# A change to a kernel

A Trainium2 kernel in Tile for eight cores. Each change is traced through the code before it is run; then its result is given, and at the end why.

## The inputs

From the reference program:

~~~python
kernel_name = 'mk_conv_preact_d2_conv_nchw64_d5a6e7'
~~~

The reference program's inputs, by name, type and shape, before any split over the cores:

~~~text
x: bfloat16 [8, 64, 256, 256]
L0_conv_w_LL: bfloat16 [64, 64]
L0_conv_b_LL: bfloat16 [64]
L0_conv_w_LH: bfloat16 [64, 64]
L0_conv_b_LH: bfloat16 [64]
L0_conv_w_HL: bfloat16 [64, 64]
L0_conv_b_HL: bfloat16 [64]
L0_conv_w_HH: bfloat16 [64, 64]
L0_conv_b_HH: bfloat16 [64]
L1_conv_weights1: bfloat16 [64, 64, 32, 32]
L1_conv_weights2: bfloat16 [64, 64, 32, 32]
~~~

## The kernel

This version passes the check below.

~~~python
import math
import ml_dtypes
import numpy as np
from concourse import bass, mybir
from concourse.libnrt import ArmIdentity
from concourse.kernels.custom_comms.operand import get_peer_info
_CORES = ("core_a", "core_b", "hbm")
_RANK_ARM = {a.logical: a for a in (ArmIdentity(k, n=128) for k in range(128))}
BF = mybir.dt.bfloat16
F32 = mybir.dt.float32
ALU = mybir.AluOpType
ACT = mybir.ActivationFunctionType
NB = 8
XR = 6
def input_shard_spec():
    return {
        "x": (None, None, _CORES, None),
        "L1_conv_weights1": (None, None, None, _CORES),
        "L1_conv_weights2": (None, None, None, _CORES),
    }
def _tables():
    n = np.arange(256)
    end = (n == 0) | (n == 255)
    eps_n = np.where(end, 1.0, 2.0)
    low = np.arange(32)
    kk = np.concatenate([low, 224 + low])
    eps_k = np.where((kk == 0) | (kk == 255), 1.0, 2.0)
    cos_l = np.cos(np.pi * n[:, None] * low[None, :] / 255.0)
    cos_k = np.cos(np.pi * n[:, None] * kk[None, :] / 255.0)
    dwf = eps_n[:, None] * cos_l
    dw = np.stack([dwf, dwf[n ^ 1]], 1).reshape(2, 128, 64).transpose(1, 0, 2)
    dh = (eps_n[:, None] * cos_k).reshape(128, 2, 64)
    ck = (cos_k * eps_k[None, :]).T.reshape(2, 2, 16, 128, 2).transpose(1, 0, 2, 4, 3)
    cl = (cos_l * np.where(low == 0, 1.0, 2.0)[None, :]).T
    bf = ml_dtypes.bfloat16
    sgn = np.array([1.0, -1.0])
    mix = np.zeros((2, 64, 2, 2, 2, 64), np.float32)
    bc = np.zeros((4, 2, 2), np.float32)
    for s2 in range(2):
        for a in range(2):
            for eh in range(2):
                for ew in range(2):
                    mix[s2, :, a, eh, ew, :] = 0.25 * sgn[s2 * eh] * sgn[a * ew] * np.eye(64)
                    bc[2 * a + s2, eh, ew] = 0.5 * sgn[s2 * eh] * sgn[a * ew]
    w1 = np.zeros((128, 774), np.float32)
    w1[:, 0:512] = mix.reshape(128, 512)
    w1[:, 512:640] = np.eye(128)
    w1[:4, 640:644] = bc.reshape(4, 4)
    w2 = np.zeros((128, 640), np.float32)
    w1[:, 646:774] = dw.reshape(128, 128)
    w2[:, 0:128] = dh.reshape(128, 128)
    w2[:64, 128:384] = ck.reshape(64, 256)
    w2[:32, 384:640] = cl
    f = np.zeros((128, 260), np.float32)
    p = np.arange(128)
    f[:, 0:128] = ((p[:, None] % 64) // 2 == (p[None, :] % 64) // 2)
    for q in range(128):
        if q % 32 < 16:
            f[q, 128 + q % 2] = 1.0 / 32.0
            f[q, 130 + q % 2] = 1.0 / (32.0 * 4096.0)
    same = (p[:, None] % 64) == (p[None, :] % 64)
    f[:, 132:260] = 255.0 * 255.0 * same * np.where((p[:, None] >= 64) & (p[None, :] >= 64), -1.0, 1.0)
    dc = np.zeros((8, 128, 2), np.float32)
    dc[0, :, 1] = 1.0
    dc[0, :64, 0] = 510.0 * 510.0
    return w1.astype(bf), w2.astype(bf), f, dc
def kernel(tc, ins, outs):
    nc = tc.nc
    out = outs[0]
    x = ins["x"]
    pid = nc.partition_id()
    t_w1, t_w2, t_f, t_dc = _tables()
    d_w1 = nc.inline_tensor(t_w1, name="tab_w1")
    d_w2 = nc.inline_tensor(t_w2, name="tab_w2")
    d_f = nc.inline_tensor(t_f, name="tab_f")
    d_dc = nc.inline_tensor(t_dc, name="tab_dc")
    with (
        tc.tile_pool(name="cst", bufs=1) as cst,
        tc.tile_pool(name="wk", bufs=2) as wk,
        tc.tile_pool(name="one", bufs=1) as one,
        tc.tile_pool(name="pb", bufs=2, space=bass.MemoryType.PSUM) as pb,
        tc.tile_pool(name="ps", bufs=2, space=bass.MemoryType.PSUM) as ps,
    ):
        w1t = cst.tile([128, 774], BF, name="w1t")
        w2t = cst.tile([128, 640], BF, name="w2t")
        fc = cst.tile([128, 260], F32, name="fc")
        dcm = cst.tile([128, 2], F32, name="dcm")
        wl1 = cst.tile([128, 64, 128], BF, name="wl1")
        wm = cst.tile([128, 2, 128], F32, name="wm")
        wsum = cst.tile([128, 128], F32, name="wsum")
        bconst = cst.tile([128, 2], F32, name="bconst")
        wn = cst.tile([128, 2, 64], BF, name="wn")
        eps_t = cst.tile([128, 1], F32, name="eps_t")
        b4 = cst.tile([4, 64], BF, name="b4")
        csrc = cst.tile([1, 64], BF, name="csrc")
        cdst = cst.tile([8, NB, 64], BF, name="cdst")
        xb = [cst.tile([128, 16, 256], BF, name=f"xb{i}") for i in range(XR)]
        slots_d = cst.tile([128, 3, 4096], BF, name="slots_d")
        slots_x = [cst.tile([128, 4, 4096], BF, name=f"slots_x{i}") for i in range(2)]
        sg = [cst.tile([16, 4, 128], F32, name=f"sg{i}") for i in range(2)]
        yr = [cst.tile([128, 4, 2, 64], BF, name=f"yr{i}") for i in range(4)]
        gall = [cst.tile([128, 16, 2, 64], BF, name=f"gall{i}") for i in range(3)]
        tz = [cst.tile([128, 64, 2, 2], BF, name=f"tz{i}") for i in range(2)]
        acc = [cst.tile([128, 2, 8], F32, name=f"acc{i}") for i in range(2)]
        mix = w1t[:, 0:512].rearrange("p (a e f) -> p a e f", a=2, e=2)
        idb = w1t[:, 512:640]
        bcf = w1t[0:4, 640:644].rearrange("p (h d) -> p h d", h=2)
        dw = w1t[:, 646:774].rearrange("p (c l) -> p c l", c=2)
        dh = w2t[:, 0:128].rearrange("p (d k) -> p d k", d=2)
        ck = w2t[0:64, 128:384].rearrange("p (d u) -> p d u", d=2)
        cl = w2t[:, 384:640]
        gm = fc[:, 0:128]
        wmode = wl1
        def load_x(b, n=1):
            t = xb[b % XR]
            s = 16 // n
            for j in range(n):
                for d in range(2):
                    nc.sync.dma_start(
                        out=t[64 * d : 64 * d + 64, s * j : s * j + s],
                        in_=x[b].rearrange("c (u d) w -> d c u w", d=2)[d][:, s * j : s * j + s],
                    )
        nc.gpsimd.memset(eps_t[:], 1e-5)
        warm = cst.tile([128, 1], F32, name="warm")
        nc.scalar.activation(out=warm[:], in_=eps_t[:], func=ACT.Sqrt)
        load_x(0, 2)
        for s, nm in enumerate("LL LH HL HH".split()):
            nc.gpsimd.dma_start(out=wn[64 * (s % 2) : 64 * (s % 2) + 64, s // 2], in_=ins["L0_conv_w_" + nm][:, :])
            nc.gpsimd.dma_start(out=b4[s : s + 1, :], in_=ins["L0_conv_b_" + nm][:].rearrange("(p o) -> p o", p=1))
        nc.gpsimd.dma_start(out=dcm[:], in_=d_dc[bass.ds(pid, 1), :, :].rearrange("r p o -> p (r o)"))
        nc.sync.dma_start(out=fc[:], in_=d_f[:, :])
        nc.sync.dma_start(out=w1t[:], in_=d_w1[:, :])
        load_x(1, 2)
        nc.sync.dma_start(out=w2t[:], in_=d_w2[:, :])
        def behind(ap):
            nc.sync.keepalive_nop([nc.sync.lower_ap(ap)])
        raw = [xb[XR - 2], xb[XR - 1]]
        prev = w2t[:]
        for o in range(2):
            for h, nm in enumerate(("L1_conv_weights1", "L1_conv_weights2")):
                behind(prev)
                prev = raw[o][64 * h : 64 * h + 64]
                nc.sync.dma_start(out=prev, in_=ins[nm][:, 32 * o : 32 * o + 32].rearrange("i o k l -> i o (k l)"))
        for b in range(2, 3):
            for d in range(2):
                behind(prev)
                prev = xb[b][64 * d : 64 * d + 64]
                nc.sync.dma_start(out=prev, in_=x[b].rearrange("c (u d) w -> d c u w", d=2)[d])
        for i in range(2):
            nc.gpsimd.memset(tz[i][:], 0.0)
            nc.gpsimd.memset(acc[i][:], 0.0)
        nc.gpsimd.memset(csrc[:], 0.0)
        for i in range(3):
            nc.vector.memset(gall[i][:], 0.0)
        recv = [t[:] for t in (slots_d, *slots_x, *sg, *yr, *gall, cdst)]
        with (
            tc.collective(replica_groups=[list(range(8))], shared_outs=recv, sems=10 * NB) as cc,
            tc.manual_schedule(engines={mybir.EngineType.PE, mybir.EngineType.DVE, mybir.EngineType.Activation, mybir.EngineType.Pool, mybir.EngineType.SP}),
        ):
            e1, e2, ey, e3, ec, ls, pd0, pd1, px0, px1 = (cc.sems[i * NB : (i + 1) * NB] for i in range(10))
            flight = []
            spec, corr, xts, st6, st1, st2, aw, mrs, biases, pdct, fs, fts, grp, tps, fin = ({} for _ in range(15))
            def stats_send(st, b, which, sem):
                pst = ps.tile([128, 512], F32, name="sm")
                nc.tensor.matmul(pst[0:2, 0:128], lhsT=st[:], rhs=gm, start=True, stop=True)
                so = wk.tile([2, 128], F32, name=f"so{which}")
                nc.vector.tensor_copy(out=so[:], in_=pst[0:2, 0:128])
                dst = sg[which][:, b % 4, :]
                n = cc.remote_dma_broadcast_einops(dst, so[:], remote_sem=sem, repeat="R p f -> S (R p) f")
                cc.wait_inc(sem, n, acquire=[dst])
            def busy(dst, n):
                for _ in range(n):
                    nc.tensor.matmul(dst, lhsT=idb, rhs=w1t[:, 0:512], start=True, stop=True)
            got = {}
            def stats_recv(*what):
                pst = ps.tile([128, 512], F32, name="sm")
                n = len(what)
                ms = wk.tile([128, n, 2], F32, name=f"ms{n}", bufs=3)
                r = wk.tile([128, n], F32, name=f"r{n}", bufs=3)
                for i, (b, which) in enumerate(what):
                    sel = fc[0:16, 128 + 2 * which : 130 + 2 * which]
                    nc.tensor.matmul(pst[:, 2 * i : 2 * i + 2], lhsT=sg[which][:, b % 4, :], rhs=sel, start=True, stop=True)
                    got[b, which] = (ms[:, i, 0:1], r[:, i : i + 1])
                nc.vector.tensor_copy(out=ms[:].rearrange("p n s -> p (n s)"), in_=pst[:, 0 : 2 * n])
                nc.vector.tensor_tensor(out=r[:], in0=ms[:, :, 0], in1=ms[:, :, 0], op=ALU.mult)
                nc.vector.tensor_tensor(out=r[:], in0=r[:], in1=ms[:, :, 1], op=ALU.min)
                nc.vector.tensor_tensor(out=r[:], in0=ms[:, :, 1], in1=r[:], op=ALU.subtract)
                nc.scalar.activation(out=r[:], in_=r[:], func=ACT.Sqrt, bias=eps_t[:], scale=1.0)
                def finish():
                    nc.vector.reciprocal(out=r[:], in_=r[:])
                return finish
            def T(b, i):
                if b >= NB:
                    return
                t = xb[b % XR]
                uh, wc = divmod(i, 2)
                if i == 0:
                    spec[b] = wk.tile([128, 2, 4, 8, 16], BF, name="spec", bufs=3)
                xt = one.tile([128, 8, 128], BF, name="xt", bufs=4)
                xts[b, i] = xt
                pt = tps[b, i] = pb.tile([128, 8, 128], BF, name="pt")
                for u in range(8):
                    nc.tensor.transpose(pt[:, u], t[:, 8 * uh + u, 128 * wc : 128 * wc + 128], idb)
            def Tc(b, i):
                if b >= NB:
                    return
                xt, pt = xts[b, i], tps.pop((b, i))
                if i % 2 and b:
                    nc.vector.tensor_copy(out=xt[:], in_=pt[:])
                else:
                    nc.scalar.copy(out=xt[:], in_=pt[:])
            def D(b, uh):
                if b >= NB:
                    return
                sp = spec[b]
                pd_ = ps.tile([128, 512], F32, name="sm")
                pv = pd_[:].rearrange("p (u f) -> p u f", u=8)
                for u in range(8):
                    for wc in range(2):
                        nc.tensor.matmul(pv[:, u], lhsT=xts[b, 2 * uh + wc][:, u, :], rhs=dw[:, wc], start=wc == 0, stop=wc == 1)
                for i in range(2):
                    nc.scalar.copy(
                        out=sp[:, i, :, :, 8 * uh : 8 * uh + 8],
                        in_=pd_[:].rearrange("p (u t s j) -> p t j s u", u=8, t=2, s=8)[:, i])
            def bn(b, n=1):
                if b >= NB:
                    return
                t = xb[b % XR]
                if b not in st6:
                    st6[b] = (wk.tile([128, 8, 6], F32, name="st6"), [])
                tile, seen = st6[b]
                for _ in range(n):
                    i = len(seen)
                    seen.append(i)
                    nc.vector.bn_stats(out=tile[:, i, :], in_=t[:, 2 * i : 2 * i + 2, :].rearrange("p u w -> p (u w)"))
            def aggr(b):
                if b >= NB:
                    return
                tile, seen = st6[b]
                assert len(seen) == 8
                st = st1[b] = wk.tile([128, 2], F32, name="st1")
                nc.vector.bn_aggr(out=st[:], in_=tile[:].rearrange("p a b -> p (a b)"))
                nc.vector.scalar_tensor_tensor(out=st[:, 1:2], in0=st[:, 0:1], scalar=st[:, 0:1], in1=st[:, 1:2], op0=ALU.mult, op1=ALU.add)
            def E1(b):
                if b < NB:
                    stats_send(st1[b], b, 0, e1[b])
            def prep_weights():
                pst = ps.tile([128, 512], F32, name="sm")
                pw = pst[:, 0:256].rearrange("p (e h o) -> p e h o", e=2, h=2)
                for dy in range(2):
                    for eh in range(2):
                        for a in range(2):
                            nc.tensor.matmul(pw[64 * dy : 64 * dy + 64, :, eh ^ dy, :], lhsT=wn[:, a, :], rhs=mix[:, a, eh, :], start=a == 0, stop=a == 1)
                for h in range(2):
                    nc.tensor.matmul(pst[64 * h : 64 * h + 64, 256:258], lhsT=b4[:], rhs=bcf[:, h, :], start=True, stop=True)
                nc.scalar.copy(out=wm[:].rearrange("p a b -> p (a b)"), in_=pst[:, 0:256])
                nc.scalar.copy(out=bconst[:], in_=pst[:, 256:258])
                nc.gpsimd.tensor_tensor(out=wsum[:], in0=wm[:, 0], in1=wm[:, 1], op=ALU.add)
            def scale(b):
                mean, r = got[b, 0]
                a = aw[b] = wk.tile([128, 2, 128], BF, name="a")
                nc.vector.tensor_scalar(out=a[:], in0=wm[:], scalar1=r, scalar2=None, op0=ALU.mult)
                mr = mrs[b] = wk.tile([128, 1], F32, name="mr")
                nc.vector.tensor_tensor(out=mr[:], in0=mean, in1=r, op=ALU.mult)
            def shift(b):
                if b >= NB:
                    return
                pst = ps.tile([128, 512], F32, name="sm")
                nc.tensor.matmul(pst[:, 0:1], lhsT=wsum[:], rhs=mrs[b][:], start=True, stop=True)
                bias = biases[b] = wk.tile([128, 2], F32, name="bias")
                nc.vector.tensor_scalar(out=bias[:], in0=bconst[:], scalar1=pst[:, 0:1], scalar2=None, op0=ALU.subtract)
            def G(b, g):
                if b >= NB:
                    return
                a, t = aw[b], xb[b % XR]
                xv = t[:, 4 * g : 4 * g + 4, :].rearrange("p u (v d) -> p d u v", d=2)
                bigs = grp[b, g] = [pb.tile([128, 512], F32, name="big", bufs=4) for _ in range(2)]
                for dx in range(2):
                    for k in range(2):
                        nc.tensor.matmul(bigs[dx][:], lhsT=a[:, dx ^ k, :], rhs=xv[:, k], start=k == 0, stop=(k == 1 and dx == 0))
                    if dx:
                        nc.tensor.matmul(bigs[dx][:], lhsT=idb, rhs=xv[:, dx], start=False, stop=True)
            def Ge(b, g):
                if b >= NB:
                    return
                bias, ac, t = biases[b], acc[b % 2], xb[b % XR]
                xv = t[:, 4 * g : 4 * g + 4, :].rearrange("p u (v d) -> p d u v", d=2)
                bigs = grp.pop((b, g))
                for dx in range(2):
                    src = bigs[dx][:].rearrange("p (u v) -> p u v", u=4)
                    ao = ac[:, 0, 2 * g + dx : 2 * g + dx + 1]
                    if dx:
                        nc.scalar.activation(out=xv[:, dx], in_=src, func=ACT.Identity, bias=bias[:, dx : dx + 1], scale=1.0, accum_out=ao)
                    else:
                        nc.vector.scalar_tensor_tensor(out=xv[:, dx], in0=src, scalar=bias[:, dx : dx + 1], in1=xv[:, dx], op0=ALU.add, op1=ALU.add, accum_out=ao)
            def sq(b, g, dve=False):
                if b >= NB:
                    return
                t, ac = xb[b % XR], acc[b % 2]
                v = t[:, 4 * g : 4 * g + 4, :].rearrange("p u w -> p (u w)")
                if dve:
                    junk = one.tile([128, 1024], BF, name="xt", bufs=4)
                    nc.vector.scalar_tensor_tensor(out=junk[:], in0=v, scalar=1.0, in1=v, op0=ALU.mult, op1=ALU.mult, accum_out=ac[:, 1, g : g + 1])
                else:
                    junk = one.tile([128, 1024], BF, name="junk")
                    nc.scalar.activation(out=junk[:], in_=v, func=ACT.Square, accum_out=ac[:, 1, g : g + 1])
            def mixed(b):
                if b >= NB:
                    return
                a, sp = aw[b], spec[b]
                py = ps.tile([128, 512], F32, name="sm")
                for j in range(4):
                    o = py[:, 128 * j : 128 * j + 128]
                    z0, z1 = (sp[:, i, j].rearrange("p s u -> p (s u)") for i in range(2))
                    nc.tensor.matmul(o, lhsT=z0, rhs=a[:, 0, :], start=True, stop=False)
                    nc.tensor.matmul(o, lhsT=z1, rhs=a[:, 1, :], start=False, stop=False)
                    nc.tensor.matmul(o, lhsT=z0, rhs=idb, start=False, stop=True)
                ys = wk.tile([128, 512], BF, name="ys")
                nc.vector.tensor_copy(out=ys[:], in_=py[:])
                n = cc.remote_dma_broadcast_einops(
                    yr[b % 4][:].rearrange("p j d o -> p (j d o)"), ys[:], remote_sem=ey[b],
                    rearrange="R (S u) f -> S (R u) f", sizes={"S": 8, "u": 16})
                cc.wait_inc(ey[b], n, acquire=[yr[b % 4][:]])
            def fix(b):
                if b >= NB:
                    return
                pst = ps.tile([128, 512], F32, name="sm")
                for dx in range(2):
                    nc.tensor.matmul(pst[:, 0:1], lhsT=fc[:, 132:260], rhs=biases[b][:, dx : dx + 1], start=dx == 0, stop=dx == 1)
                corr[b] = wk.tile([128, 1], F32, name="corr", bufs=3)
                nc.vector.tensor_scalar(out=corr[b][:], in0=pst[:, 0:1], scalar1=dcm[:, 1:2], scalar2=None, op0=ALU.mult)
            def total(b):
                if b >= NB:
                    return
                st = st2[b] = wk.tile([128, 2], F32, name="st2")
                nc.vector.tensor_reduce(out=st[:], in_=acc[b % 2][:], op=ALU.add, axis=mybir.AxisListType.X)
            def E2(b):
                if b < NB:
                    stats_send(st2[b], b, 1, e2[b])
            def dct(b):
                y = yr[b % 4]
                pst = pdct[b] = ps.tile([128, 512], F32, name="sm")
                for l in range(4):
                    for h in range(2):
                        for d in range(2):
                            nc.tensor.matmul(
                                pst[64 * h : 64 * h + 64, 32 * l : 32 * l + 32],
                                lhsT=y[:, l, d, :], rhs=dh[:, d, 32 * h : 32 * h + 32],
                                start=d == 0, stop=d == 1)
            def norm(b):
                mean, r = got[b, 1]
                pst = pdct[b]
                md = wk.tile([128, 1], F32, name="md")
                nc.vector.scalar_tensor_tensor(out=md[:], in0=mean, scalar=dcm[:, 0:1], in1=corr[b][:], op0=ALU.mult, op1=ALU.subtract)
                z = tz[b % 2]
                zv = z[:].rearrange("p (k l) m h -> p k l m h", l=4)
                for h in range(2):
                    q = slice(64 * h, 64 * h + 64)
                    src = pst[q, 0:128].rearrange("p (l m k) -> p k l m", l=4, m=2)
                    nc.vector.tensor_scalar(out=zv[q, :, :, :, h], in0=src, scalar1=r[q], scalar2=None, op0=ALU.mult)
                for h, (m, mm, c) in enumerate(((0, 0, 0), (60, 1, 31))):
                    q = slice(64 * h, 64 * h + 64)
                    nc.vector.tensor_scalar(out=z[q, m, mm, h : h + 1], in0=pst[q, c : c + 1], scalar1=md[q], scalar2=r[q], op0=ALU.subtract, op1=ALU.mult)
            def modes(b, warm=2):
                z = tz[b % 2]
                pf = ps.tile([128, 512], F32, name="sm")
                busy(pf[:], warm)
                for m in range(64):
                    nc.tensor.matmul(pf[:, 4 * m : 4 * m + 4], lhsT=wmode[:, m, :], rhs=z[:, m].rearrange("p m h -> p (m h)"), start=True, stop=True)
                f = fs[b] = wk.tile([128, 4, 4, 16], BF, name="f")
                nc.vector.tensor_copy(out=f[:], in_=pf[:, 0:256].rearrange("p (k l j) -> p l j k", k=16, l=4))
            def turn(b):
                f = fs[b]
                ptt = pb.tile([128, 8, 128], BF, name="pt")
                for l in range(4):
                    nc.tensor.transpose(ptt[0:64, l, :], f[:, l].rearrange("p j k -> p (j k)"), idb)
                ft = fts[b] = wk.tile([64, 4, 64], BF, name="ft")
                tv = ptt[:, 0:4, :].rearrange("p l (o m) -> p m l o", m=2)
                nc.vector.tensor_copy(out=ft[0:32], in_=tv[0:32, 0])
                nc.scalar.copy(out=ft[32:64], in_=tv[32:64, 1])
            def rows(b, warm=0):
                ft = fts[b]
                pg = ps.tile([128, 512], F32, name="sm")
                busy(pg[:], warm)
                gs = wk.tile([128, 2, 4, 64], BF, name="gs")
                for d in range(2):
                    nc.tensor.matmul(pg[:, 256 * d : 256 * d + 256], lhsT=ck[:, d, :], rhs=ft[:].rearrange("p l o -> p (l o)"), start=True, stop=True)
                nc.scalar.copy(out=gs[:, 0].rearrange("p l o -> p (l o)"), in_=pg[:, 0:256])
                nc.vector.tensor_copy(out=gs[:, 1].rearrange("p l o -> p (l o)"), in_=pg[:, 256:512])
                ga = gall[b % 3]
                if b:
                    nc.gpsimd.keepalive_nop([nc.gpsimd.lower_ap(gall[(b - 1) % 3][0:32])])
                if b >= 2:
                    nc.gpsimd.clobber_nop([nc.gpsimd.lower_ap(gall[(b + 1) % 3][0:32])])
                n = 0
                for d in range(2):
                    n += cc.remote_dma_broadcast_einops(
                        ga[0:32, :, d, :], gs[:, d], remote_sem=e3[b],
                        rearrange="R (S u) l o -> S (R l) u o", sizes={"S": 8, "u": 16})
                cc.wait_inc(e3[b], n, acquire=[ga[0:32]])
            def s4(b, g):
                t = xb[b % XR]
                ga = gall[b % 3]
                for h in range(2):
                    big = pb.tile([128, 2, 256], F32, name="big", bufs=4)
                    for i in range(2):
                        u = 4 * g + 2 * h + i
                        if h:
                            nc.tensor.matmul(big[:, i, :], lhsT=idb, rhs=t[:, u, :], start=True, stop=False)
                        nc.tensor.matmul(big[:, i, :], lhsT=ga[:, u].rearrange("p d o -> p (d o)"), rhs=cl, start=h == 0, stop=True)
                    dst = t[:, 4 * g + 2 * h : 4 * g + 2 * h + 2, :]
                    if h:
                        nc.scalar.copy(out=dst, in_=big[:])
                    else:
                        nc.vector.tensor_tensor(out=dst, in0=big[:], in1=dst, op=ALU.add)
            def credit(b):
                nc.gpsimd.clobber_nop([nc.gpsimd.lower_ap(slots_d[:]), nc.gpsimd.lower_ap(slots_x[b % 2][:])])
                n = cc.remote_dma_broadcast_einops(cdst[:, b, :], csrc[:], remote_sem=ec[b], repeat="R p f -> S (R p) f")
                cc.wait_inc(ec[b], n, acquire=[cdst[:, b, :]])
                nc.gpsimd.clobber_nop([nc.gpsimd.lower_ap(cdst[:, b, :])])
            def write(b, src, r, u0, u1):
                us = 0.091 * (u1 - u0)
                for d in range(2):
                    ahead, k = 0.0, len(flight)
                    while k and ahead < 3.0:
                        k -= 1
                        ahead += flight[k][1]
                    if ahead >= 3.0 and k:
                        nc.sync.clobber_nop([nc.sync.lower_ap(flight[k - 1][0])])
                    dst = out[b].rearrange("o (r u d) w -> r d o u w", r=8, d=2)[r, d][:, u0:u1]
                    part = src[64 * d : 64 * d + 64]
                    flight.append((part, us))
                    nc.sync.dma_start(out=dst, in_=part, cond=pid == 0)
            def peer(base, r):
                return get_peer_info(_RANK_ARM[base + r].pa, _RANK_ARM[base].pa)
            def sent(b, r, base):
                cc.wait_inc(ls[b], 2 * peer(base, r).peer_dma_mask.bit_count(), acquire_for_writing=[xb[b % XR][:]], block_collective=True)
            def send(b, h):
                t = xb[b % XR]
                flat = t[:].rearrange("p u w -> p (u w)")
                sx = slots_x[b % 2]
                w = slice(2048 * h, 2048 * h + 2048)
                sd, px = (pd0, pd1)[h][b], (px0, px1)[h][b]
                for arm in tc.SwitchCoreId([mybir.EngineType.Pool], n=128):
                    r = arm.logical % 8
                    base = arm.logical - r
                    if r:
                        if h == 0 and b >= 2:
                            sent(b - 2, r, base)
                        p = peer(base, r)
                        dst, sem = (slots_d[:, r - 1, w], sd) if r < 4 else (sx[:, r - 4, w], px)
                        cc.remote_dma(dst, flat[:, w], remote_sem=sem, local_sem=ls[b], pid=p.peer_pid, routing_id=p.peer_routing_id, dma_engine_mask=p.peer_dma_mask)
                    else:
                        got = [sum(peer(base, q).peer_dma_mask.bit_count() for q in qs) for qs in (range(1, 4), range(4, 8))]
                        cc.wait_inc(sd, got[0], acquire=[slots_d[:, :, w]])
                        cc.wait_inc(px, got[1], acquire=[sx[:, :, w]])
            def writes(b):
                t = xb[b % XR]
                sx = slots_x[b % 2]
                def part(tile, i, h):
                    return tile[:, i, 2048 * h : 2048 * h + 2048].rearrange("p (u w) -> p u w", u=8)
                for h in range(2):
                    write(b, t[:, 8 * h : 8 * h + 8], 0, 8 * h, 8 * h + 8)
                for h in range(2):
                    for r in range(1, 4):
                        write(b, part(slots_d, r - 1, h), r, 8 * h, 8 * h + 8)
                    if b == 0:
                        for r in range(4, 8):
                            write(b, part(sx, r - 4, h), r, 8 * h, 8 * h + 8)
                if b:
                    for h in range(2):
                        for r in range(4, 8):
                            write(b, part(sx, r - 4, h), r, 8 * h, 8 * h + 8)
            def spread(eng, o, i0, i1):
                v = raw[o][:].rearrange("p u w -> p (u w)").rearrange("p (c q) -> p q c", q=64)
                for i in range(i0, i1):
                    dst, src = wl1[:, 8 * i : 8 * i + 8, 64 * o : 64 * o + 64], v[:, 8 * i : 8 * i + 8]
                    if eng is nc.scalar:
                        nc.scalar.copy(out=dst, in_=src)
                    else:
                        eng.tensor_copy(out=dst, in_=src)
            def tail(b):
                if 2 <= b and b - 2 + XR < NB:
                    load_x(b - 2 + XR)
                writes(b)
            def ask(b, which):
                if b < NB:
                    fin[b, which] = stats_recv((b, which))
            def know(b, which):
                if b < NB:
                    fin[b, which]()
                    if which:
                        norm(b)
                    else:
                        scale(b)
            prep_weights()
            bn(0, 8)
            T(0, 0)
            Tc(0, 0)
            T(0, 1)
            Tc(0, 1)
            aggr(0)
            E1(0)
            T(0, 2)
            Tc(0, 2)
            D(0, 0)
            T(0, 3)
            Tc(0, 3)
            bn(1, 3)
            ask(0, 0)
            D(0, 1)
            know(0, 0)
            spread(nc.gpsimd, 0, 0, 8)
            warmup = pb.tile([128, 512], F32, name="big", bufs=4)
            busy(warmup[:], 4)
            shift(0)
            for g in range(4):
                G(0, g)
                Ge(0, g)
                sq(0, g, g == 3)
                if g < 3:
                    bn(1)
            total(0)
            E2(0)
            mixed(0)
            behind(yr[0][:])
            load_x(3)
            fix(0)
            T(1, 0)
            spread(nc.vector, 1, 0, 6)
            Tc(1, 0)
            spread(nc.scalar, 1, 6, 8)
            bn(1, 2)
            aggr(1)
            T(1, 1)
            ask(0, 1)
            dct(0)
            know(0, 1)
            E1(1)
            behind(sg[0][:, 1, :])
            load_x(4)
            modes(0, 5)
            Tc(1, 1)
            turn(0)
            D(1, 0)
            bn(2)
            T(1, 2)
            Tc(1, 2)
            ask(1, 0)
            rows(0)
            know(1, 0)
            behind(gall[0][0:32])
            load_x(5)
            shift(1)
            T(1, 3)
            Tc(1, 3)
            G(1, 0)
            Ge(1, 0)
            sq(1, 0)
            bn(2)
            s4(0, 0)
            s4(0, 1)
            send(0, 0)
            s4(0, 2)
            s4(0, 3)
            send(0, 1)
            tail(0)
            G(1, 1)
            D(1, 1)
            Ge(1, 1)
            bn(2)
            G(1, 2)
            mixed(1)
            sq(1, 1)
            Ge(1, 2)
            bn(2)
            G(1, 3)
            sq(1, 2)
            Ge(1, 3)
            bn(2, 2)
            sq(1, 3)
            T(2, 0)
            Tc(2, 0)
            total(1)
            bn(2, 2)
            E2(1)
            aggr(2)
            fix(1)
            E1(2)
            T(2, 1)
            Tc(2, 1)
            bn(3, 2)
            D(2, 0)
            ask(1, 1)
            dct(1)
            know(1, 1)
            ask(2, 0)
            modes(1)
            T(2, 2)
            know(2, 0)
            turn(1)
            Tc(2, 2)
            shift(2)
            G(2, 0)
            Ge(2, 0)
            rows(1)
            sq(2, 0)
            T(2, 3)
            Tc(2, 3)
            bn(3, 2)
            G(2, 1)
            Ge(2, 1)
            sq(2, 1)
            D(2, 1)
            for g in range(4):
                s4(1, g)
                if g == 1:
                    credit(1)
                    send(1, 0)
            send(1, 1)
            tail(1)
            mixed(2)
            G(2, 2)
            Ge(2, 2)
            bn(3, 2)
            sq(2, 2)
            G(2, 3)
            Ge(2, 3)
            bn(3, 2)
            sq(2, 3)
            aggr(3)
            E1(3)
            total(2)
            T(3, 0)
            Tc(3, 0)
            E2(2)
            T(3, 1)
            Tc(3, 1)
            fix(2)
            bn(4, 4)
            D(3, 0)
            T(3, 2)
            Tc(3, 2)
            ask(3, 0)
            T(3, 3)
            know(3, 0)
            Tc(3, 3)
            D(3, 1)
            shift(3)
            for b in range(2, NB):
                n, m = b + 1, b + 2
                G(n, 0)
                ask(b, 1)
                dct(b)
                Ge(n, 0)
                bn(m)
                G(n, 1)
                know(b, 1)
                T(m, 0)
                Tc(m, 0)
                Ge(n, 1)
                modes(b)
                sq(n, 0)
                T(m, 1)
                turn(b)
                Tc(m, 1)
                G(n, 2)
                rows(b)
                Ge(n, 2)
                sq(n, 1)
                bn(m, 2)
                D(m, 0)
                mixed(n)
                G(n, 3)
                bn(m)
                aggr(m)
                Ge(n, 3)
                sq(n, 2)
                T(m, 2)
                E1(m)
                sq(n, 3)
                Tc(m, 2)
                s4(b, 0)
                fix(n)
                bn(m + 1)
                T(m, 3)
                total(n)
                Tc(m, 3)
                s4(b, 1)
                E2(n)
                credit(b)
                send(b, 0)
                ask(m, 0)
                bn(m + 1)
                s4(b, 2)
                know(m, 0)
                D(m, 1)
                s4(b, 3)
                shift(m)
                bn(m + 1, 2)
                send(b, 1)
                tail(b)
            for arm in tc.SwitchCoreId([mybir.EngineType.Pool], n=128):
                r = arm.logical % 8
                if r:
                    for b in range(NB - 2, NB):
                        sent(b, r, arm.logical - r)
~~~

## The check

Each version is built for the chip and then run in the instruction-level simulator with its race detector on. The run must end, and the outputs must be finite and agree with the reference within bounds. A version can fail by a data race, a semaphore race, a deadlock, NaN or inf, wrong values, a read of memory that it has not written, or a refusal by the build. The simulator fills memory that was never written with NaN and refuses most reads of bytes that still belong to an earlier tile. Tile gives a tile its slot at its first write; tiles of one tag take their slots in the order in which the code first writes them, while other ready work may be reordered; a deadlock over slots is found when the kernel is built.

## Change 1, to the kernel above

~~~diff
--- before.py
+++ after.py
@@ -205,7 +205,7 @@
                 if b >= NB:
                     return
                 xt, pt = xts[b, i], tps.pop((b, i))
-                if i % 2 and b:
+                if i % 2 and b > 1:
                     nc.vector.tensor_copy(out=xt[:], in_=pt[:])
                 else:
                     nc.scalar.copy(out=xt[:], in_=pt[:])
@@ -517,137 +517,90 @@
             for g in range(4):
                 G(0, g)
                 Ge(0, g)
-                sq(0, g, g == 3)
                 if g < 3:
                     bn(1)
+                if g:
+                    sq(0, g - 1)
+            sq(0, 3, True)
             total(0)
             E2(0)
             mixed(0)
             behind(yr[0][:])
             load_x(3)
+            spread(nc.gpsimd, 1, 0, 2)
+            T(1, 0)
             fix(0)
-            T(1, 0)
-            spread(nc.vector, 1, 0, 6)
+            spread(nc.vector, 1, 2, 6)
             Tc(1, 0)
             spread(nc.scalar, 1, 6, 8)
-            bn(1, 2)
-            aggr(1)
             T(1, 1)
+            Tc(1, 1)
             ask(0, 1)
             dct(0)
+            bn(1)
             know(0, 1)
+            bn(1)
+            aggr(1)
+            modes(0, 4)
             E1(1)
             behind(sg[0][:, 1, :])
             load_x(4)
-            modes(0, 5)
-            Tc(1, 1)
+            T(1, 2)
             turn(0)
             D(1, 0)
-            bn(2)
-            T(1, 2)
+            rows(0)
             Tc(1, 2)
-            ask(1, 0)
-            rows(0)
-            know(1, 0)
             behind(gall[0][0:32])
             load_x(5)
+            bn(2)
+            ask(1, 0)
+            T(1, 3)
+            know(1, 0)
             shift(1)
-            T(1, 3)
             Tc(1, 3)
             G(1, 0)
             Ge(1, 0)
-            sq(1, 0)
-            bn(2)
+            G(1, 1)
             s4(0, 0)
+            Ge(1, 1)
             s4(0, 1)
             send(0, 0)
+            D(1, 1)
             s4(0, 2)
             s4(0, 3)
             send(0, 1)
             tail(0)
-            G(1, 1)
-            D(1, 1)
-            Ge(1, 1)
+            G(1, 2)
+            sq(1, 0)
             bn(2)
-            G(1, 2)
             mixed(1)
+            Ge(1, 2)
             sq(1, 1)
-            Ge(1, 2)
-            bn(2)
+            bn(2, 2)
             G(1, 3)
+            T(2, 0)
+            Ge(1, 3)
             sq(1, 2)
-            Ge(1, 3)
             bn(2, 2)
             sq(1, 3)
-            T(2, 0)
+            bn(2, 2)
             Tc(2, 0)
+            aggr(2)
             total(1)
-            bn(2, 2)
-            E2(1)
-            aggr(2)
-            fix(1)
             E1(2)
             T(2, 1)
+            E2(1)
             Tc(2, 1)
+            D(2, 0)
+            fix(1)
             bn(3, 2)
-            D(2, 0)
-            ask(1, 1)
-            dct(1)
-            know(1, 1)
             ask(2, 0)
-            modes(1)
             T(2, 2)
             know(2, 0)
-            turn(1)
             Tc(2, 2)
             shift(2)
-            G(2, 0)
-            Ge(2, 0)
-            rows(1)
-            sq(2, 0)
-            T(2, 3)
-            Tc(2, 3)
             bn(3, 2)
-            G(2, 1)
-            Ge(2, 1)
-            sq(2, 1)
-            D(2, 1)
-            for g in range(4):
-                s4(1, g)
-                if g == 1:
-                    credit(1)
-                    send(1, 0)
-            send(1, 1)
-            tail(1)
-            mixed(2)
-            G(2, 2)
-            Ge(2, 2)
-            bn(3, 2)
-            sq(2, 2)
-            G(2, 3)
-            Ge(2, 3)
-            bn(3, 2)
-            sq(2, 3)
-            aggr(3)
-            E1(3)
-            total(2)
-            T(3, 0)
-            Tc(3, 0)
-            E2(2)
-            T(3, 1)
-            Tc(3, 1)
-            fix(2)
-            bn(4, 4)
-            D(3, 0)
-            T(3, 2)
-            Tc(3, 2)
-            ask(3, 0)
-            T(3, 3)
-            know(3, 0)
-            Tc(3, 3)
-            D(3, 1)
-            shift(3)
-            for b in range(2, NB):
+            for b in range(1, NB):
                 n, m = b + 1, b + 2
                 G(n, 0)
                 ask(b, 1)
@@ -660,6 +613,10 @@
                 Tc(m, 0)
                 Ge(n, 1)
                 modes(b)
+                if b == 1:
+                    T(n, 3)
+                    Tc(n, 3)
+                    D(n, 1)
                 sq(n, 0)
                 T(m, 1)
                 turn(b)
~~~

### Trace

1. The diff in order.
 - `Tc`: the odd-index copy for b=1 moves from DVE to ACT (tags `xt`, `pt`).
 - Head: `sq(0, g)` lags one group. `spread(nc.gpsimd, 1, 0, 2)` is new and the DVE part becomes 2 to 6 (`wl1`, `raw[1]`). `bn(1)`, `aggr(1)`, `E1(1)`, `modes(0, 4)`, `T(1,2)`, `rows(0)`, `ask(1,0)`, `G(1,*)`, `sq(1,*)` and `D(1,1)` are reordered (tags `sm`, `pt`, `big`, `xt`).
 - The handwritten block for b=1 is removed, and the loop becomes `range(1, NB)`.
 - Inside the loop, for b=1, `T(2,3)`, `Tc(2,3)`, `D(2,1)` are added after `modes`.

2. `Tc` change. `nc.scalar.copy` from PSUM bf16 to SBUF bf16 is already used for the even indices. ACT may read PSUM in any dtype, so the operand is legal. For b=2 the odd index stays on DVE.

3. Is all of `wl1` written before `modes(0)`? For o=0, the Pool does i=0..7. For o=1, Pool does 0,1, DVE does 2..5 and ACT does 6,7. The union is 0..7 with 8 q each, so 64 columns are covered without overlap. Pool reads and writes SBUF only. `load_x(5)` overwrites `xb[5]`, which is `raw[1]`, and comes later in the code than all three copies, so the tracked WAR covers the new Pool reader. `load_x(4)` overwrites `raw[0]`, read by the earlier Pool spread.

4. Could that Pool work block a send? It stands behind the sends of `E2(0)` and `mixed(0)`, and before those of `E1(1)` and `rows(0)`. It needs only `raw[1]`, a load from the start of the SP queue. No peer message is needed for that load, so no cycle forms.

5. `bn` counts, since `aggr` asserts 8.
 - b=1: 3, then 3 in the g loop, then 1+1 = 8, then `aggr(1)`.
 - b=2: 1, 1, 2, 2, 2 = 8, then `aggr(2)`.
 - b=3: 2+2 before the loop, then 1+2+1 = 8 at loop b=1, then `aggr(m)`.
 - b=4: 1+1+2 = 4 at loop b=1, the removed `bn(4, 4)`. Loop b=2 adds 4.
 `st6` has two slots; `bn(3)` starts after `aggr(2)`, so at most two are live.

6. What the removed block supplied for b=1..3. The loop at b=1 has n=2, m=3: `G(2,0..3)`, `Ge`, `sq(2,*)`, `mixed(2)`, `fix(2)`, `total(2)`, `E2(2)`, `T(3,0..3)`, `D(3,0)`, `D(3,1)`, `E1(3)`, `ask(3,0)`, `know(3,0)`, `shift(3)`, and `s4(1,*)`, `credit(1)`, `send(1,*)`, `tail(1)`. `credit(1)` still precedes `send(1, 0)`, so the single `slots_d` keeps its guard. `tail(1)` loads nothing because of `2 <= b`. What the loop needs beforehand: `shift(2)`, `know(2,0)`, `fix(1)`, `E2(1)` and `mixed(1)` all stand before it. `T(2,0..2)` and `D(2,0)` do too; only `T(2,3)` and `D(2,1)` are missing, and the `if b == 1` branch gives them.

7. Does `T(2,3)` read overwritten data? It now follows `Ge(2,0)` and `Ge(2,1)`, which write rows 0..3 and 4..7 of `xb[2]`. With i=3, `uh, wc = divmod(3, 2)` is (1,1), so the transpose reads rows 8..15. `Ge(2,2)`, the first writer of rows 8..11, comes later. The bytes are still the input. `mixed(2)` comes after `D(2,1)`, so `spec[2]` is complete.

8. The same question for b=1: `T(1,3)` precedes `G(1,0)`, and `aggr(1)` is far earlier. All `bn(2)` calls precede `Ge(2,0)`.

9. `xt`, four slots, in first-write order: (0,0)..(0,3) take 0..3, junk of `sq(0,3,True)` 0, (1,0) 1, (1,1) 2, (1,2) 3, (1,3) 0, (2,0) 1, (2,1) 2, (2,2) 3, (3,0) 0, (2,3) 1, (3,1) 2, (3,2) 3, (3,3) 1. (2,0) needs `D(1,0)`, (2,2) needs `D(1,1)`, (2,3) needs `D(2,0)`, (3,2) and (3,3) need `D(2,1)`: each stands earlier. (4,0) on slot 0 needs `D(3,0)`, and (4,2) on slot 3 needs `D(3,1)` at the end of loop b=1.

10. `pt`, two slots. `T(1,2)` and `turn(0)` are live together, after `Tc(1,0)` and `Tc(1,1)`. `Tc(1,2)` comes after `rows(0)` on ACT, but PE reaches `D` and `rows` without it. `T(1,3)` then follows `Tc(1,2)`. In loop b=1, `Tc(3,0)` and `Tc(2,3)` precede `T(3,1)` and `turn(1)`. No third live tile.

11. `sm`, two slots. `ask(0,1)` and `dct(0)` hold both; `norm` reads the second before `modes(0,4)`, and between stand only `bn` calls and `aggr(1)`. Then `E1(1)`, `D(1,0)` and `rows(0)` follow, each evacuated by code already issued. In loop b=1 between `dct(1)` and `know(1,1)` there are only `Ge`, `bn`, `G`, none with `sm`. The inserted `D(2,1)` takes one after `modes(1)`, whose tile `f` evacuates.

12. `big`, four slots. `G(1,1)` takes two; `s4(0,0)` takes two more, those of `G(1,0)`, read by `Ge(1,0)` before. `Ge(1,1)` comes before `s4(0,1)`. On DVE, the add of `s4(0,0)` precedes `Ge(1,1)`, yet needs only `gall[0]` and PE matmuls already queued. `rows(0)` is sent before on every core, so this closes.

13. Two-slot tiles: `aw[3]` replaces `aw[1]`, last read in `mixed(1)`; `biases[3]` replaces `biases[1]`, last read in `fix(1)`. `acc[0]` is rewritten by `Ge(2,*)` after `total(0)`. All earlier in code.

14. Remote reuse. `gall[0]` is rewritten at `rows(3)`; a peer's `rows(2)` clobbers `gall[0]` after its `s4(0)`, and `rows(3)` keeps alive `gall[2]` of all senders. `yr[1]` is rewritten by `mixed(5)` in loop b=4, while `dct(1)` is in loop b=1, the same distance of three trips as for later images. `sg[0]` slot 1 is rewritten by `E1(5)` in loop b=3, after `ask(1,0)` in the head, with the `rows` exchanges between.

15. Lagged `sq(0, g-1)`: it reads rows already written by `Ge(0, g-1)`; `sq(0,3,True)` and all columns precede `total(0)`. `sq(1,*)` and `total(1)` keep that order.

16. No fault is found. The riskiest new access is `T(2,3)` after two `Ge` groups of its image, closed by `8 * uh + u` starting at row 8. The forecast is a pass.

Verdict before the run: it passes the check (chance of passing: 90 in 100).

### Result

The version passed the check.

## Why change 1 passed

A near version deadlocked:

~~~text
concourse.bass_interp.DeadlockException: Deadlock detected!
Tile pt_587 (needed by I-588, InstMatmult from kernel.py::376) is waiting for a slot of tag 'pt' (without tag= or offset=, a tile's tag is its name) of pool 'pb' (bufs=2); all of that tag's slots are held by pt_450, pt_578.
If the tiles on a line above must be live at the same time, raise bufs= for their tag or give some of them another tag.
Core 0, ins I-589, InstMatmult from kernel.py::376 deadlocked waiting for instruction I-588, InstMatmult from kernel.py::376 to start in instruction I-589
[cut]
~~~

From that version to this one:

~~~diff
--- before.py
+++ after.py
@@ -206,5 +206,5 @@
                     return
                 xt, pt = xts[b, i], tps.pop((b, i))
-                if i % 2 and b:
+                if i % 2 and b > 1:
                     nc.vector.tensor_copy(out=xt[:], in_=pt[:])
                 else:
@@ -535,4 +535,5 @@
             spread(nc.scalar, 1, 6, 8)
             T(1, 1)
+            Tc(1, 1)
             ask(0, 1)
             dct(0)
@@ -547,5 +548,4 @@
             T(1, 2)
             turn(0)
-            Tc(1, 1)
             D(1, 0)
             rows(0)
@@ -563,4 +563,5 @@
             G(1, 1)
             s4(0, 0)
+            Ge(1, 1)
             s4(0, 1)
             send(0, 0)
@@ -570,5 +571,4 @@
             send(0, 1)
             tail(0)
-            Ge(1, 1)
             G(1, 2)
             sq(1, 0)
~~~

The tightest place is `pt`, two slots of pool `pb`, where the head issues `T(1, 2)` before `turn(0)`. `T(1, 1)` holds a slot until `Tc(1, 1)` reads it, and `T(1, 2)` holds one until `Tc(1, 2)`, after `rows(0)`. `turn(0)` needs a slot for `ptt`. In this version `Tc(1, 1)` stands right after `T(1, 1)`, so only `T(1, 2)` and `turn(0)` are live together; `turn(0)` empties `ptt` by its own copies, and `D(1, 0)` needs only `xts` of indices 0 and 1.

The near version had `Tc(1, 1)` after `turn(0)`. Under the old condition it ran on DVE, behind `turn(0)`'s `nc.vector.tensor_copy`, which waits for transposes that wait for a slot. The message gives `pt_587` waiting, `pt_450` and `pt_578` holding. Line 376 of the kernel is the `nc.tensor.transpose` of `turn`, so the waiting tile is the `ptt` of `turn(0)`; by the order of the code the holders are the tiles of `T(1, 1)` and `T(1, 2)`, and the eight transposes of `T(1, 2)` fill the numbers between 578 and 587.

Moving that copy to ACT alone would not help, since `turn(0)` has an ACT copy too (not run). The moved `Ge(1, 1)` reads `big` and stands after `turn(0)` in both versions, so it has no part in this deadlock. The earlier kernel also had `Tc(1, 1)` before `turn(0)`, and `T(1, 2)` after it. The deciding rule, two slots with first writes in code order and, under `tc.manual_schedule`, each engine's instructions in code order, is in the code, the stated check and the message taken together. The near version gave no program, so nothing would reach a chip.

The trace in hindsight. Step 10 decided it: "`T(1,2)` and `turn(0)` are live together, after `Tc(1,0)` and `Tc(1,1)`", with no third live tile. It names the pair and the copy that frees the slot.

Step 13 is false at "last read in `mixed(1)`": `G(1, 3)` comes after `mixed(1)` and reads `aw[1]`. The conclusion survives, because `scale(3)` runs only in `know(m, 0)` of the trip b=1, after `G(1, 3)`.

The counts of step 5 (8 for b=1, 2 and 3; 4 plus 4 for b=4) recount correctly.

The pass settles, for the simulator, the doubts about the remote reuse of `gall`, `yr` and `sg` in step 14.

To carry over. When producers and consumers of a two-slot PSUM tag are reordered under a manual schedule, list the live tiles at each first write, and check that no copy freeing a slot stands on its engine behind an instruction that waits for that slot.
